# A change to a kernel

A Trainium2 kernel in raw Bass. Each change is traced through the code before it is run; then its result is given, and at the end why.

## The inputs

From the reference program:

~~~python
kernel_name = 'mk_prb_d1_jaxref_r8_83dc16'
~~~

The reference program's inputs, by name, type and shape:

~~~text
L0_attn_hidden_states: float32 [4, 1024, 256]
L0_attn_w_q: float32 [256, 256]
L0_attn_w_k: float32 [256, 256]
L0_attn_w_v: float32 [256, 256]
L0_attn_w_o: float32 [256, 256]
L0_attn_eg_w1: float32 [64, 256]
L0_attn_eg_b1: float32 [64]
L0_attn_eg_w2: float32 [1, 64]
L0_attn_eg_b2: float32 [1]
L0_attn_memory_gate: float32 [16]
L0_attn_fine_memories: float32 [4, 16, 16, 16]
L0_attn_fine_memory_norms: float32 [4, 16, 16]
L0_ffn_gate_weight: float32 [8, 256]
L0_ffn_w_gate: float32 [8, 176, 256]
L0_ffn_w_up: float32 [8, 176, 256]
L0_ffn_w_down: float32 [8, 256, 176]
L0_ffn_sw_gate: float32 [352, 256]
L0_ffn_sw_up: float32 [352, 256]
L0_ffn_sw_down: float32 [256, 352]
~~~

## The kernel

This version passes the check below. Parts that the changes do not touch are left out, as marked.

~~~python
import numpy as np
import concourse.bass as bass
from concourse import mybir
from contextlib import ExitStack
F32 = mybir.dt.float32
F32R = mybir.dt.float32r
BF16 = mybir.dt.bfloat16
I32 = mybir.dt.int32
ALU = mybir.AluOpType
ACT = mybir.ActivationFunctionType
AX = mybir.AxisListType
P = 128
B, SEQ, H = 4, 1024, 256
T = B * SEQ
NTA = T // P
NT = SEQ // P
NS = 2
ST = SEQ // NS
TS = ST // P
KC = H // P
NH, HD, NM = 16, 16, 4
HH = NH // KC
HE = HD + 1
E, F, FS = 8, 176, 352
TOP = 2
FC = F // 2
G1 = H // 4
EPS = 1e-6
LN_EPS = 1e-5
NP = NH // 2
PP = NP // KC
# ... lines 32 to 34 left out
WN = CC + 2 * (NM + 1)
BP = 512 // WN
NB3 = -(-NP // BP)
SF = (P, P, FS - 2 * P)
# ... lines 39 to 44 stand in the diff
WQKV = KC * 3 * H
W_PIECE, Q_PIECE = WUP // B, WQKV // B
D_PIECE = E * 2 * H // B
def places(nc, scope):
    def sb(name, shape, dt=F32):
        return scope.enter_context(nc.sbuf_tensor(name, shape, dt))
    def bank(name):
        return scope.enter_context(nc.psum_tensor(name, [P, 512], F32))
    def sem(name):
        return scope.enter_context(nc.semaphore(name))
# ... lines 55 to 59 left out
def chain(eng, done, before=0):
    links = [0]
    def link(ins):
        links[0] += 1
# ... lines 64 to 70 stand in the diff
        x_in = [sb(f"x_in{u}", [P, NT, H]) for u in range(2)]
        xn = [sb(f"xn{u}", [P, NT, H]) for u in range(2)]
# ... lines 73 to 75 left out
        sd = [sb(f"sd{i}", [P, len(SF), H], F32R) for i in range(2)]
        stage_w = sb("stage_w", [P, W_PIECE + Q_PIECE])
        stage_d = sb("stage_d", [FC, D_PIECE])
# ... lines 79 to 86 stand in the diff
        ln_eps, half_neg, neg = sb("ln_eps", [P, NT]), sb("half_neg", [P, NT]), sb("neg", [P, NT])
        varp, rstd, shift = sb("varp", [P, NT]), sb("rstd", [P, NT]), sb("shift", [P, NT])
        logit = sb("logit", [P, NT, E])
        r_b, r_c = sb("r_b", [P, NT, E]), sb("r_c", [P, NT, E])
        r_s = sb("r_s", [P, TOP, NT, E])
        r_m = sb("r_m", [P, 4, NT])
        mask = sb("mask", [P, NT + 1, E], BF16)
# ... lines 94 to 105 stand in the diff
            taken[buffer] += size
            return part if m is None else part.rearrange("p (n m) -> p n m", m=m)
# ... lines 108 to 111 left out
        blk_first, blk_e, start = (carve("w", NI) for _ in range(3))
# ... lines 113 to 116 left out
        exs = silu[:, 0, 0:TOP * NTA * E].rearrange("p (k t e) -> p k t e", k=TOP, e=E)
        moved = hf[:, 0, 0:TOP * NTA * E].rearrange("p (t e) -> p t e", e=E)
        ps_a = [bank(f"t_a{i}") for i in range(2)]
        ps_g = [bank(f"t_g{i}") for i in range(2)]
        ps_u = [bank(f"t_u{i}") for i in range(2)]
# ... lines 122 to 130 stand in the diff
        s_g, s_u, s_silu, s_gu, s_hh, s_hl, s_y, s_base = (
            sem("t_g"), sem("t_u"), sem("t_silu"), sem("t_gu"), sem("t_hh"), sem("t_hl"), sem("t_y"),
            sem("t_base"))
        s_lgT, s_lg, s_mask, s_pre, s_pos, s_slot = (
            sem("t_lgT"), sem("t_lg"), sem("t_mask"), sem("t_pre"), sem("t_pos"), sem("t_slot"))
        s_tab, s_exp = sem("t_tab"), sem("t_exp")
        s_wh, s_wl, s_dve, s_pool = sem("t_wh"), sem("t_wl"), sem("t_dve"), sem("t_pool")
        POOL_LINKS = 3
        NB = NS * len(SF)
        per_batch = [
            (s_stage, 48), (s_bst[0], 16), (s_bst[1], 16), (s_mv, 1),
# ... lines 142 to 148 stand in the diff
        st_g = flat[0][:, 0:n_g].rearrange("p (k n) -> p k n", k=KC)
        st_u = flat[0][:, n_g:n_g + n_u].rearrange("p (k n) -> p k n", k=KC)
        st_d = flat[1][:, 0:len(SF) * H].rearrange("p (f n) -> p f n", f=len(SF))
# ... lines 152 to 161 left out
        def _(sp):
            def tokens(u, index):
                sp.dma_start(x_in[u][:, :, :], x_tok[bass.ds(index, 1), :, :, :]
                             .rearrange("b p t c -> p (b t) c")).then_inc(s_x[u], 16)
            sp.wait_ge(s_x[0], 16)
            tokens(0, 0)
            sp.dma_start(st_g, d["sg_t"].rearrange("(k p) n -> p k n", p=P)).then_inc(s_sw, 16)
            sp.dma_start(st_u, d["su_t"].rearrange("(k p) n -> p k n", p=P)).then_inc(s_sw, 16)
# ... lines 170 to 181 stand in the diff
                                 ).then_inc(s_stage, 16)
                    sp.dma_start(stage_w[:, W_PIECE:], d["w_qkv"][:, bass.ds((b - 2) * Q_PIECE, Q_PIECE)]
                                 ).then_inc(s_stage, 16)
                    sp.dma_start(stage_d[:, :], d["wd_all"][:, bass.ds((b - 2) * D_PIECE, D_PIECE)]
                                 ).then_inc(s_stage, 16)
                    sp.wait_ge(s_xn, b * NT + NT)
                    sp.dma_start(xn_d[bass.ds(b - 2, 1), :, :, :].rearrange("b p t c -> p (b t) c"),
                                 xn[u][:, :, :]).then_inc(s_xst[u], 16)
# ... lines 190 to 200 stand in the diff
        @block.tensor
        def _(pe):
            pe.wait_ge(s_pro, 1)
# ... lines 204 to 209 stand in the diff
                    for s in range(NS):
                        pe.wait_ge(s_xn, b * NT + (s + 1) * TS)
                        for kc in range(KC):
                            if s:
                                pe.wait_ge(s_xl, b * NS * KC + kc + 1)
                            else:
                                pe.wait_ge(s_lg, b * NS)
                            for j in range(TS):
                                mm = pe.transpose(ps_a[kc][:, j * P:(j + 1) * P],
                                                  xn[u][:, s * TS + j, kc * P:(kc + 1) * P],
                                                  c["ident"][:, :])
                            mm.then_inc(s_xT, 1)
                    def hidden(k):
# ... lines 223 to 225 left out
                        if k % len(SF) == 0:
                            pe.wait_ge(s_xl, b * NS * KC + (s + 1) * KC)
                        pe.wait_ge(s_silu, b * NB + k - 1)
                        if k == 0:
                            pe.wait_ge(s_pos, b)
                        for kc in range(KC):
                            mm = three(pe, ps_g[k % 2][0:rows, :],
                                       [sg[i][:, kc, f * P:f * P + rows] for i in range(2)],
                                       [xT[i][:, kc, sup] for i in range(2)], kc == 0, kc == KC - 1)
                        mm.then_inc(s_g, 1)
                        rows = SF[f]
                        pe.wait_ge(s_gu, b * NB + k - 1)
                        for kc in range(KC):
                            mm = three(pe, ps_u[k % 2][0:rows, :],
                                       [su[i][:, kc, f * P:f * P + rows] for i in range(2)],
                                       [xT[i][:, kc, sup] for i in range(2)], kc == 0, kc == KC - 1)
                        mm.then_inc(s_u, 1)
                    def logits(s):
                        pe.wait_ge(s_silu, b * NB + s * len(SF) + 1)
                        pe.wait_ge(s_xl, b * NS * KC + KC + s + 1)
                        if s:
# ... lines 247 to 253 stand in the diff
                    def down(s):
                        pe.wait_ge(s_hl, b * NB + (s + 1) * len(SF))
# ... lines 256 to 261 stand in the diff
                                           [sd[i][0:SF[f], f, :] for i in range(2)],
                                           f == 0, f == len(SF) - 1)
                            if j % 2:
                                mm.then_inc(s_y, 1)
                    hidden(0)
# ... lines 267 to 274 stand in the diff
                    down(1)
                    pe.wait_ge(s_mask, b + 1)
                    pe.wait_ge(s_silu, b * NB + NB)
                    pe.matmul(ps_g[0][:, 0:(NT + 1) * E], before_bf[:, :],
                              mask[:, :, :], start=True, stop=False)
                    for i in range(NT):
                        mm = pe.matmul(ps_g[0][:, (i + 1) * E:(NT + 1) * E], ones_bf[:, :],
# ... lines 282 to 287 stand in the diff
                act.dma_start(to, source).then_inc(c["s_load"], 16)
# ... lines 289 to 293 left out
            def normed(b, u, stored):
                act.wait_ge(s_rstd, b + 1)
                act.wait_ge(s_xst[u], stored)
# ... lines 297 to 301 left out
            with act.Fori(0, B // 2) as it:
                for u in range(2):
                    b = it * 2 + (2 + u)
                    for s in range(NS):
                        for kc in range(KC):
                            act.wait_ge(s_xT, b * NS * KC + s * KC + kc + 1)
                            act.activation(xT[0][:, kc, s * ST:(s + 1) * ST], ps_a[kc][:, :],
                                           ACT.Copy).then_inc(s_xh, 1)
                    def silu_of(k):
                        s, f = k // len(SF), SF_ORDER[k % len(SF)]
                        act.wait_ge(s_g, b * NB + k + 1)
                        act.wait_ge(s_gu, b * NB + k - 1)
# ... lines 314 to 320 stand in the diff
                        s, f = k // len(SF), SF_ORDER[k % len(SF)]
                        act.wait_ge(s_gu, b * NB + k + 1)
                        act.wait_ge(s_y, b * 2 * NS + 2 * s)
                        act.activation(hT[0][0:SF[f], f, :], hf[0:SF[f], k % 2, :], ACT.Copy).then_inc(s_hh, 1)
                    def logits_out(s):
                        act.wait_ge(s_lgT, b * NS + s + 1)
                        act.wait_ge(s_slot, b)
# ... lines 328 to 338 left out
                    act.wait_ge(s_stage, b * 48 + 48)
                    for part, st, size in pieces:
                        act.activation(w[part][0][:, bass.ds((b - 2) * size, size)], st, ACT.Copy).then_inc(s_wh, 1)
# ... lines 342 to 347 left out
                    normed(b + 1, 1 - u, (it + 1 + u) * 16)
            act.wait_ge(s_slot, B + 2)
            act.wait_ge(s_wl, (B + 2) * 3)
# ... lines 351 to 357 stand in the diff
            dve.memset(ln_eps[:, :], LN_EPS)
            dve.memset(neg[:, :], -1.0)
            dve.memset(half_neg[:, :], -0.5).then_inc(s_neg, 1)
            def norm_stats(b, u, loaded):
                dve.wait_ge(s_x[u], loaded)
                dve.wait_ge(s_xn, b * NT)
                for t in range(NT):
                    ins = dve.bn_stats(stats[:, t, :], x_in[u][:, t, :])
                ins.then_inc(s_st, 1)
                dve.wait_ge(s_st, b + 1)
                dve.memset(tick[:, :], 0.0)
                for t in range(NT):
                    ins = dve.bn_aggr(meanvar[:, t, :], stats[:, t, :])
                ins.then_inc(s_mv, 1)
            norm_stats(2, 0, 32)
            dve.wait_ge(c["s_load"], c["n_load"] * 16)
            dve.tensor_copy(before_bf[:, :], c["before"][:, :]).then_inc(s_pro, 1)
# ... lines 375 to 380 stand in the diff
                    link, links = chain(dve, s_dve, b * TOKEN_LINKS)
                    for s in range(NS):
                        for kc in range(KC):
                            sup = slice(s * ST, (s + 1) * ST)
                            dve.wait_ge(s_xh, b * NS * KC + s * KC + kc + 1)
                            dve.tensor_tensor(xT[1][:, kc, sup], ps_a[kc][:, :],
                                              xT[0][:, kc, sup].bitcast(F32), ALU.subtract).then_inc(s_xl, 1)
                    def rows_of(k):
                        f = SF_ORDER[k % len(SF)]
                        dve.wait_ge(s_silu, b * NB + k + 1)
                        dve.wait_ge(s_u, b * NB + k + 1)
                        dve.wait_ge(s_hl, b * NB + k - 1)
                        dve.tensor_tensor(hf[0:SF[f], k % 2, :], ps_u[k % 2][0:SF[f], :],
                                          silu[0:SF[f], k % 2, :], ALU.mult).then_inc(s_gu, 1)
                    def low(k):
                        f = SF_ORDER[k % len(SF)]
                        dve.wait_ge(s_hh, b * NB + k + 1)
                        dve.tensor_tensor(hT[1][0:SF[f], f, :], hf[0:SF[f], k % 2, :],
                                          hT[0][0:SF[f], f, :].bitcast(F32), ALU.subtract).then_inc(s_hl, 1)
# ... lines 400 to 417 stand in the diff
                        dve.tensor_tensor(w[part][1][:, at], st, w[part][0][:, at].bitcast(F32),
                                          ALU.subtract).then_inc(s_wl, 1)
                    low(4)
                    rows_of(5)
                    low(5)
# ... lines 423 to 454 left out
                    link(dve.tensor_tensor(pos[:, :, :], pos[:, :, :],
                                           c["region"][:, :].unsqueeze(1).broadcast_to([P, NT, E]), ALU.add))
                    dve.tensor_tensor(r_b[:, :, :], r_s[:, 0, :, :], pos[:, :, :], ALU.mult)
                    link(dve.tensor_tensor(r_c[:, :, :], r_s[:, 1, :, :], pos[:, :, :], ALU.mult))
                    dve.tensor_reduce(slot_f[:, 0, :], r_b[:, :, :], AX.X, ALU.add)
                    link(dve.tensor_reduce(slot_f[:, 1, :], r_c[:, :, :], AX.X, ALU.add))
# ... lines 461 to 475 stand in the diff
            link(dve.tensor_copy(count_i[:, :], count_f[:, :]))
            link(dve.tensor_scalar(count_i[:, :], count_i[:, :], 7, None, ALU.logical_shift_right))
# ... lines 478 to 487 left out
            link(dve.tensor_tensor(tmp[:, :, :], oh[:, :, :], per_block(first[:, 0:E]), ALU.mult))
            link(dve.tensor_reduce(blk_first[:, :], tmp[:, :, :], AX.X, ALU.add))
# ... lines 490 to 497 stand in the diff
            digit = [e_f[:, j:j + (passes - 1) * UNROLL + 1:UNROLL] for j in range(UNROLL + 2)]
            link(dve.tensor_copy(pack[:, :], digit[UNROLL + 1]))
            for j in reversed(range(UNROLL + 1)):
# ... lines 501 to 506 stand in the diff
                                   shift_e[:, :].unsqueeze(1).broadcast_to([P, TOP * NTA, E]), ALU.mult))
# ... lines 508 to 510 left out
            link(dve.tensor_scalar(moved_s[:, :], moved_s[:, :], float(2 * P), None, ALU.add))
# ... lines 512 to 523 left out
        def _(pool):
# ... lines 525 to 528 left out
            pool.wait_ge(s_neg, 1)
            def scale_and_shift(b):
                link, links = chain(pool, s_pool, b * POOL_LINKS)
                pool.wait_ge(s_mv, b + 1)
                link(pool.tensor_tensor(varp[:, :], meanvar[:, :, 1], ln_eps[:, :], ALU.add))
# ... lines 534 to 555 stand in the diff
        sb, bank, sem = places(nc, scope)
        xg = [sb(f"xg{i}", [P, H]) for i in range(UNROLL)]
        g_i = [sb(f"g_i{i}", [P, 1], I32) for i in range(UNROLL)]
        xb = [[sb(f"xb{q}{i}", [P, KC, P], F32R) for i in range(2)] for q in range(2)]
        silu = [sb(f"silu2{q}", [P, F]) for q in range(2)]
# ... lines 561 to 565 left out
        ps_h = [bank(f"e_h{q}") for q in range(2)]
# ... lines 567 to 602 stand in the diff
            sp.wait_ge(s_y, SLOTS + 3)
            sp.dma_start(grouped_y[SLOTS:SLOTS + 1, :, :].rearrange("i p c -> p (i c)"), y_sb[0][:, :]
# ... lines 605 to 612 stand in the diff
                for kc in range(KC):
                    mm = pe.transpose(ps_x[q][:, kc * P:(kc + 1) * P], xg[j_buf][:, kc * P:(kc + 1) * P],
                                      c["ident"][:, :])
                mm.then_inc(s_xT, 1)
            pe.wait_ge(s_init, 1)
            for j in range(2):
                pe.wait_ge(s_ga[j], 16)
                transposed(j, j)
            def down(at_dn, n, q):
                pe.wait_ge(s_hl, n - 1)
                pe.wait_ge(s_y, n - 3)
                for f in range(2):
                    cols = bass.ds(at_dn + f * H, H)
                    mm = three(pe, ps_y[q][:, 0:H], [hb[q][i][:, f, :] for i in range(2)],
                               [w["wd"][i][:, cols] for i in range(2)], f == 0, f == 1)
                mm.then_inc(s_dn, 1)
            with pe.Fori(0, SLOTS // UNROLL) as it:
# ... lines 630 to 633 left out
                at = [columns(-2), columns(-1), columns(0)]
                for u in range(UNROLL):
# ... lines 636 to 638 left out
                    pe.wait_ge(s_xl, n + 1)
                    pe.wait_ge(s_h, n - 1)
                    for kc in range(KC):
                        cols = bass.ds(at_up + kc * E * 2 * F, 2 * F)
                        mm = three(pe, ps_up[q][:, 0:2 * F], [xb[q][i][:, kc, :] for i in range(2)],
# ... lines 644 to 651 left out
                    for f in range(2):
                        mm = pe.transpose(ps_h[o][0:FC, f * P:(f + 1) * P], h_sb[o][:, f * FC:(f + 1) * FC],
                                          c["ident"][:, :])
                    mm.then_inc(s_hT, 1)
            word = pe.value_load(c["pack"][0:1, SLOTS // UNROLL:SLOTS // UNROLL + 1],
                                 min_val=0, max_val=E ** (UNROLL + 2) - 1)
# ... lines 658 to 680 left out
        def _(dve):
# ... lines 682 to 684 left out
            for i in range(2):
                ins = (dve.tensor_scalar(hb[0][i][:, :, :], c["ident"][0:FC, :].unsqueeze(1).broadcast_to([FC, 2, P]),
                                       0.0, None, ALU.mult))
            ins.then_inc(s_init, 1)
            for j in range(2):
                dve.wait_ge(s_xh, 5 + j)
                dve.tensor_tensor(xb[j][1][:, :, :], ps_x[j][:, 0:H].rearrange("p (k n) -> p k n", k=KC),
                                  xb[j][0][:, :, :].bitcast(F32), ALU.subtract).then_inc(s_xl, 1)
            def result(n, q, stored):
                dve.wait_ge(s_dn, n - 1)
                dve.wait_ge(s_yst[q], stored)
                dve.tensor_copy(y_sb[q][:, :], ps_y[q][:, 0:H]).then_inc(s_y, 1)
            with dve.Fori(0, SLOTS // UNROLL) as it:
                for u in range(UNROLL):
                    n = it * UNROLL + (u + 4)
                    q, o = u % 2, (u - 1) % 2
                    dve.wait_ge(s_silu, n + 1)
                    dve.wait_ge(s_hT, n - 1)
                    dve.tensor_tensor(h_sb[q][:, :], ps_up[q][:, F:2 * F], silu[q][:, :],
                                      ALU.mult).then_inc(s_h, 1)
                    dve.wait_ge(s_xh, n + 3)
                    dve.tensor_tensor(xb[q][1][:, :, :], ps_x[q][:, 0:H].rearrange("p (k n) -> p k n", k=KC),
                                      xb[q][0][:, :, :].bitcast(F32), ALU.subtract).then_inc(s_xl, 1)
# ... lines 708 to 711 left out
            result(SLOTS + 4, 0, SLOTS * 8 + 16)
        @block.gpsimd
        def _(pool):
            for signal, count in start_at:
# ... lines 716 to 738 stand in the diff
    fill = {t: [] for t in range(NT)}
# ... lines 740 to 777 left out
NR = 8
RING = [x for x in ATT_ORDER if x[0] not in ("weights", "split", "fine")]
TURN = {use: n for n, use in enumerate(RING)}
def attention_phase(nc, d, c, w):
    with ExitStack() as scope:
        sb, bank_, sem = places(nc, scope)
        x_in = c["x_in"]
# ... lines 785 to 813 left out
        prod, part = sb("prod", [P, NP, NM, 2 * HD]), sb("part", [P, NP, 2, 2 * HD])
# ... lines 815 to 827 left out
        s_dve, s_pool = sem("a_dve"), sem("a_pool")
        s_tick, s_qtot = sem("a_tick"), sem("a_qtot")
        s_ga = [sem(f"a_ga{i}") for i in range(4)]
        s_x = c["s_x"]
# ... lines 832 to 837 left out
        s_xh, s_xl, s_v = sem("a_xh"), sem("a_xl"), sem("a_v")
        s_elu, s_elu_used, s_sq, s_sk = sem("a_elu"), sem("a_elu_used"), sem("a_sq"), sem("a_sk")
        s_ph, s_pl, s_st = ({what: sem(f"a_{n}_{what}") for what in ("q", "k")} for n in ("ph", "pl", "st"))
        s_first = {what: sem(f"a_first_{what}") for what in ("q", "k")}
        s_with = sem("a_with")
        s_mem, s_zero = sem("a_mem"), sem("a_zero")
# ... lines 844 to 849 left out
        DVE_LINKS, POOL_LINKS = 78, 25
# ... lines 851 to 885 left out
        def use_bank(pe, b, item, items):
# ... lines 887 to 893 left out
            for k, bb in before:
# ... lines 895 to 897 left out
                at = read_count(bb + off, name, m, j)
# ... lines 899 to 924 left out
        def _(sp):
            def fetch(b):
                sp.dma_start(x_in[:, :, :], x_src[bass.ds(b - 1, 1), :, :, :].rearrange("b p t c -> p (b t) c")
                             ).then_inc(s_x, 16)
# ... lines 929 to 963 left out
        def _(pe):
            pe.wait_ge(s_ones, 1)
            for m in range(KC):
                mm = pe.matmul(ring[NR - 1][:, 0:NM], ones[:, :], c["norms"][:, m, :],
# ... lines 968 to 970 left out
            def walk(b, items):
                for item in items:
# ... lines 973 to 978 left out
                    if what == "xT":
                        pe.wait_ge(s_x, bb * 16 + 16)
                        for i in range(TS):
                            mm = pe.transpose(ps[:, i * P:(i + 1) * P],
                                              x_in[:, n * TS + i, j * P:(j + 1) * P], c["ident"][:, :])
                    elif what in ("q", "k"):
                        pe.wait_ge(s_xl, bb * NS * KC + (n + 1) * KC)
                        for kc in range(KC):
                            at = kc * 3 * H + (what == "k") * H + j * P
                            mm = three(pe, ps[:, :], [w["wqkv"][i][:, at:at + P] for i in range(2)],
# ... lines 989 to 1133 left out
        def _(dve):
# ... lines 1135 to 1177 left out
            def walk(b, items):
                link, links = chain(dve, s_dve, b * DVE_LINKS)
                for what, off, n, j in items:
# ... lines 1181 to 1200 left out
                    elif what in ("q", "k"):
# ... lines 1202 to 1216 left out
                        if (what, n, j) == ("q", NS - 1, KC - 1):
                            dve.tensor_tensor(qtot[:, :], qsum[:, :, 0], qsum[:, :, 1], ALU.add).then_inc(s_qtot, 1)
                            dve.wait_ge(s_qtot, bb + 1)
                            for m in range(KC):
                                ins = dve.tensor_scalar(qmean[:, m, :], ones[:, :], qtot[:, m:m + 1], 1.0 / SEQ,
# ... lines 1222 to 1291 left out
                    elif what == "state":
# ... lines 1293 to 1298 left out
                        ins = dve.tensor_tensor(kv[:, :, :].rearrange("p k (h e) -> p k h e", e=HE),
# ... lines 1300 to 1309 left out
                    elif what == "fine":
                        if j == 0:
                            dve.wait_ge(s_att, b * NT + t)
                        half = slice(j * PP, (j + 1) * PP)
# ... lines 1314 to 1324 left out
        def _(pool):
# ... lines 1326 to 1336 left out
            def walk(b, items):
# ... lines 1338 to 1345 left out
                def fetch(t):
                    pool.wait_ge(s_tick, b * NT + t)
                    pool.tensor_tensor(tick_a[:, :], c["lane"][:, :], c["lane"][:, :],
                                       ALU.add).then_inc(s_tick, 1)
                    for k in range(TOP):
                        pool.indirect_dma_start(
                            yg[t % 4][:, k, :], None, d["grouped_y"],
                            bass.IndirectOffsetOnAxis(ap=from_b[:, k, t:t + 1], axis=0)).then_inc(s_ga[t % 4], 16)
# ... lines 1354 to 1374 left out
                assert links[0] == POOL_LINKS, links[0]
            over_batches(pool, walk)
def build(nc, d):
    with ExitStack() as scope:
# ... lines 1379 to 1387 stand in the diff
                loads.append((t[:, :, :], d[name].rearrange("(k p) n -> p k n", p=P)))
# ... lines 1389 to 1391 left out
        c["from"], c["cw"] = sb("from_row", [P, TOP, NTA], I32), sb("cw", [P, TOP, NTA])
        c["x_in"], c["s_x"] = sb("xn_in", [P, NT, H]), sem("a_x")
        w = {"wqkv": [sb(f"wqkv{i}", [P, WQKV], F32R) for i in range(2)]}
        with ExitStack() as experts:
# ... lines 1396 to 1401 stand in the diff
            tokens_phase(nc, d, c, w)
            experts_phase(nc, d, c, w)
        attention_phase(nc, d, c, w)
def kernel(**inputs):
# ... lines 1406 to 1408 left out
    part = np.arange(P)
# ... lines 1410 to 1416 left out
    arrays = {
# ... lines 1418 to 1436 left out
        "causal": np.triu(np.ones((P, P), np.float32)),
        "hi_of": np.stack([(part // 64 == k) & (part // HD % 4 < 2) for k in range(2)], 1).astype(np.float32),
        "lo_of": np.stack([(part // 64 == k) & (part // HD % 4 == 2) for k in range(2)], 1).astype(np.float32),
        "same_head": (part[:, None] // HD == np.arange(HH)[None, :]).astype(np.float32),
# ... lines 1441 to 1454 stand in the diff
    build(nc, d)
    r = _run(nc, [{"in_" + k: v for k, v in arrays.items()}], core_ids=[0])
    return r.results[0]["out"].reshape(B, SEQ, H)
~~~

## The check

Each version is built for the chip and then run in the instruction-level simulator with its race detector on. The run must end, and the outputs must be finite and agree with the reference within bounds. A version can fail by a data race, a semaphore race, a deadlock, NaN or inf, wrong values, a read of memory that it has not written, or a refusal by the build. The simulator fills memory that was never written with NaN and refuses most reads of bytes that still belong to an earlier tile. The race detector takes semaphore waits and drains, with what follows from them, as order. Queue order serves between TensorE's matmuls and transposes, except in the row-tile case below; on another engine it does not order a compute instruction's write after an earlier compute instruction's read, whatever the distance. It also counts as data races, when nothing orders them, two engines on one PSUM bank and 32-partition quadrant, reads included; two matmuls from different row tiles of one tiling mode into one bank and quadrant; and two Pool instructions in which different Q7 cores both read or both write the same 16 partitions, the cores being counted from each operand's start partition. A wait on an engine's compute instruction covers its earlier compute instructions. Most reads of SBUF or PSUM bytes last written under another tensor's name are refused, padding included.

## Change 1, to the kernel above

~~~diff
--- before.py
+++ after.py
@@ -39,6 +39,8 @@
 SF_ORDER = (2, 0, 1)
 NBLK = TOP * T // P + E - 1
 UNROLL = 4
+COLS = E * T // P
+HALF = TOP * NT // 2
 SLOTS = -(-(NBLK + 1) // UNROLL) * UNROLL
 NI = SLOTS + 8
 WUP = KC * E * 2 * F
@@ -64,7 +66,7 @@
         ins.then_inc(done, 1)
         eng.wait_ge(done, before + links[0])
     return link, links
-TOKEN_LINKS = 15
+TOKEN_LINKS = 17
 def tokens_phase(nc, d, c, w):
     with ExitStack() as scope:
         sb, bank, sem = places(nc, scope)
@@ -79,8 +81,7 @@
         silu = sb("silu1", [P, 2, ST])
         hf = sb("hf", [P, 2, ST])
         hT = [sb(f"hT{i}", [P, len(SF), ST], F32R) for i in range(2)]
-        base_sb = c["x_in"][:, :, :].rearrange("p (s t) c -> p s t c", s=NS)
-        logitT = sb("logitT", [P, ST])
+        base_sb = [t[:, :, :].rearrange("p (s t) c -> p s t c", s=NS) for t in x_in]
         stats = sb("stats", [P, NT, 6])
         meanvar = sb("meanvar", [P, NT, 2])
         tick, tick_p, tick_s = sb("tick", [P, 1]), sb("tick_p", [P, 1]), sb("tick_s1", [P, 1])
@@ -94,12 +95,15 @@
         ones_bf, before_bf = sb("ones_bf", [P, P], BF16), sb("before_bf", [P, P], BF16)
         pos = sb("pos", [P, NT, E])
         slot_f = sb("slot_f", [P, TOP, NT])
-        number = [sb(f"number{u}", [P, NT], I32) for u in range(2)]
-        zeros = sb("zeros", [P, E * T // P], I32)
-        slot_i = [sb(f"slot_i{u}", [P, TOP, NT], I32) for u in range(2)]
+        slot_i = sb("slot_i", [P, TOP * NT], I32)
+        slot_col, slot_row = sb("slot_col", [P, TOP * NT], I32), sb("slot_row", [P, TOP * NT], I32)
+        at_col, at_row = sb("at_col", [P, TOP * NT]), sb("at_row", [P, TOP * NT])
+        spare = c["x_in"][:, :, :].rearrange("p t c -> p (t c)").bitcast(BF16)
+        in_row = spare[:, 0:HALF * 2 * P].rearrange("p (i r n) -> p i r n", i=HALF, r=2)
+        in_col = spare[:, HALF * 2 * P:HALF * (2 * P + COLS)].rearrange("p (i n) -> p i n", i=HALF)
         count_i = sb("count_i", [P, E], I32)
         taken = {"x": 0, "w": 0}
-        old = {"x": x_in[1][:, :, :].rearrange("p t n -> p (t n)"), "w": stage_w[:, :]}
+        old = {"x": xn[1][:, :, :].rearrange("p t n -> p (t n)"), "w": stage_w[:, :]}
         def carve(buffer, n, m=None):
             size = n * (m or 1)
             part = old[buffer][:, taken[buffer]:taken[buffer] + size]
@@ -122,9 +126,9 @@
         ps_y = [bank(f"t_y{i}") for i in range(2)]
         s_const, s_sw, s_swh, s_swl, s_pro = (
             sem("t_const"), sem("t_sw"), sem("t_swh"), sem("t_swl"), sem("t_pro"))
-        s_stage, s_tick, s_zero, s_listed, s_neg = (
-            sem("t_stage"), sem("t_tick"), sem("t_zero"), sem("t_listed"), sem("t_neg"))
-        s_x, s_xst, s_sc = ([sem(f"t_{n}{u}") for u in range(2)] for n in ("x", "xst", "sc"))
+        s_stage, s_neg = sem("t_stage"), sem("t_neg")
+        s_hot, s_put, s_list = sem("t_hot"), sem("t_put"), sem("t_list")
+        s_x, s_xst = ([sem(f"t_{n}{u}") for u in range(2)] for n in ("x", "xst"))
         s_bst = [sem(f"t_bst{s}") for s in range(NS)]
         s_st, s_mv, s_rstd, s_xn = sem("t_st"), sem("t_mv"), sem("t_rstd"), sem("t_xn")
         s_xT, s_xh, s_xl = sem("t_xT"), sem("t_xh"), sem("t_xl")
@@ -142,7 +146,7 @@
             (s_rstd, 1), (s_xn, NT), (s_xT, NS * KC), (s_xh, NS * KC), (s_xl, NS * KC), (s_g, NB),
             (s_u, NB), (s_silu, NB), (s_gu, NB), (s_hh, NB), (s_hl, NB), (s_y, 2 * NS), (s_base, 2 * NS),
             (s_lgT, NS), (s_lg, NS), (s_mask, 1), (s_pre, 1), (s_pos, 1), (s_slot, 1), (s_wh, 3),
-            (s_wl, 3), (s_st, 1), (s_tick, 1), (s_dve, TOKEN_LINKS), (s_pool, POOL_LINKS)]
+            (s_wl, 3), (s_st, 1), (s_hot, 2), (s_put, 2), (s_list, 2), (s_dve, TOKEN_LINKS), (s_pool, POOL_LINKS)]
         per_pass = [(s[u], n) for s, n in ((s_x, 16), (s_xst, 16)) for u in range(2)]
         flat = [xn[u][:, :, :].rearrange("p t n -> p (t n)") for u in range(2)]
         n_g, n_u = KC * (FS + E), KC * FS
@@ -170,12 +174,11 @@
             sp.dma_start(st_d[:, 0:2, :], d["sd_t"][0:2 * P, :].rearrange("(f p) n -> p f n", p=P)
                          ).then_inc(s_sw, 16)
             sp.dma_start(st_d[0:SF[2], 2, :], d["sd_t"][2 * P:FS, :]).then_inc(s_sw, 16)
-            sp.wait_ge(s_zero, 1)
-            sp.dma_start(d["lists"].rearrange("(p n) c -> p (n c)", p=P), zeros[:, :]).then_inc(s_listed, 16)
             with sp.Fori(0, B // 2) as it:
                 for u in range(2):
                     b = it * 2 + (2 + u)
-                    sp.wait_ge(s_base, b * 2 * NS)
+                    for s in range(NS):
+                        sp.wait_ge(s_bst[s], b * 16)
                     tokens(1 - u, (b - 1) % B)
                     sp.wait_ge(s_wl, b * 3)
                     sp.dma_start(stage_w[:, 0:W_PIECE], d["w_up"][:, bass.ds((b - 2) * W_PIECE, W_PIECE)]
@@ -190,11 +193,10 @@
                     for s in range(NS):
                         sp.wait_ge(s_base, b * 2 * NS + 2 * (s + 1))
                         sp.dma_start(base_d[bass.ds((b - 2) * NS + s, 1), :, :, :]
-                                     .rearrange("s p t c -> p (s t) c"), base_sb[:, s, :, :]
+                                     .rearrange("s p t c -> p (s t) c"), base_sb[u][:, s, :, :]
                                      ).then_inc(s_bst[s], 16)
             for u in range(2):
                 sp.wait_ge(s_xst[u], (B // 2 + 1) * 16)
-                sp.wait_ge(s_sc[u], B // 2 * 16 * TOP * NT)
             for s in range(NS):
                 sp.wait_ge(s_bst[s], (B + 2) * 16)
             sp.wait_ge(c["s_load"], c["n_load"] * 16)
@@ -204,6 +206,13 @@
             pe.wait_ge(s_swl, len(shared))
             pe.wait_ge(s_swh, len(shared))
             pe.wait_ge(c["s_load"], c["n_load"] * 16)
+            def put(b, half):
+                pe.wait_ge(s_hot, b * 2 + half + 1)
+                for i in range(HALF):
+                    for part in range(2):
+                        mm = pe.matmul(ps_y[half][:, 0:COLS], in_row[:, i, part, :], in_col[:, i, :],
+                                       start=(i == 0 and part == 0), stop=(i == HALF - 1 and part == 1))
+                mm.then_inc(s_put, 1)
             with pe.Fori(0, B // 2) as it:
                 for u in range(2):
                     b = it * 2 + (2 + u)
@@ -247,7 +256,7 @@
                             pe.wait_ge(s_lg, b * NS + s)
                         for j in range(TS):
                             mm = pe.matmul(ps_a[s][:, j * E:(j + 1) * E],
-                                           logitT[SF[2]:SF[2] + E, j * P:(j + 1) * P],
+                                           silu[SF[2]:SF[2] + E, s, j * P:(j + 1) * P],
                                            c["ident"][SF[2]:SF[2] + E, SF[2]:SF[2] + E],
                                            start=True, stop=True)
                         mm.then_inc(s_lgT, 1)
@@ -256,6 +265,8 @@
                         for j in range(TS):
                             if j % 2 == 0:
                                 pe.wait_ge(s_base, b * 2 * NS + 2 * s + j // 2 - 1)
+                                if s == 0:
+                                    pe.wait_ge(s_list, (b - 1) * 2 + j // 2 + 1)
                             for f in range(len(SF)):
                                 mm = three(pe, ps_y[j // 2][:, (j % 2) * H:(j % 2 + 1) * H],
                                            [hT[i][0:SF[f], f, j * P:(j + 1) * P] for i in range(2)],
@@ -267,8 +278,10 @@
                     hidden(1)
                     logits(0)
                     hidden(2)
+                    put(b - 1, 0)
                     hidden(3)
                     hidden(4)
+                    put(b - 1, 1)
                     logits(1)
                     down(0)
                     hidden(5)
@@ -282,6 +295,9 @@
                                        mask[:, i, :].unsqueeze(1).broadcast_to([P, NT - i, E]),
                                        start=False, stop=(i == NT - 1))
                     mm.then_inc(s_pre, 1)
+            pe.wait_ge(s_base, (B + 2) * 2 * NS)
+            for half in range(2):
+                put(B + 1, half)
         @block.scalar
         def _(act):
             for to, source in c["loads"]:
@@ -314,7 +330,7 @@
                         ins = act.activation(silu[0:SF[f], k % 2, :], ps_g[k % 2][0:SF[f], :], ACT.Silu)
                         if f == 2:
                             act.wait_ge(s_lgT, b * NS + s)
-                            ins = act.activation(logitT[SF[2]:SF[2] + E, :],
+                            ins = act.activation(silu[SF[2]:SF[2] + E, k % 2, :],
                                                  ps_g[k % 2][SF[2]:SF[2] + E, :], ACT.Copy)
                         ins.then_inc(s_silu, 1)
                     def high(k):
@@ -351,7 +367,7 @@
             act.activation(ex[:, :, :], c["dist"][:, :, :], ACT.Exp).then_inc(s_exp, 1)
         @block.vector
         def _(dve):
-            dve.memset(zeros[:, :], 0).then_inc(s_zero, 1)
+            dve.memset(c["lists"][:, :], 0)
             dve.memset(ones_bf[:, :], 1.0)
             dve.memset(mask[:, NT, :], 0.0)
             dve.memset(c["run"][:, :], 0.0)
@@ -375,6 +391,10 @@
             for n, (st, parts) in enumerate(shared):
                 dve.wait_ge(s_swh, n + 1)
                 dve.tensor_tensor(parts[1], st, parts[0].bitcast(F32), ALU.subtract).then_inc(s_swl, 1)
+            def listed(b, half):
+                dve.wait_ge(s_put, b * 2 + half + 1)
+                dve.wait_ge(s_list, b * 2 + half)
+                dve.tensor_tensor(c["lists"][:, :], ps_y[half][:, 0:COLS], c["lists"][:, :], ALU.add).then_inc(s_list, 1)
             with dve.Fori(0, B // 2) as it:
                 for u in range(2):
                     b = it * 2 + (2 + u)
@@ -400,18 +420,22 @@
                     def residual(s):
                         for j in range(2):
                             dve.wait_ge(s_y, b * 2 * NS + 2 * s + j + 1)
-                            dve.wait_ge(s_bst[s], b * 16)
                             t = s * TS + 2 * j
-                            dve.tensor_tensor(base_sb[:, s, 2 * j:2 * j + 2, :],
+                            dve.tensor_tensor(base_sb[u][:, s, 2 * j:2 * j + 2, :],
                                               ps_y[j][:, :].rearrange("p (t n) -> p t n", n=H),
                                               x_in[u][:, t:t + 2, :], ALU.add).then_inc(s_base, 1)
                     rows_of(0)
                     rows_of(1)
                     low(0)
+                    rows_of(2)
+                    low(1)
                     norm_stats(b + 1, 1 - u, it * 16 + (32 + 16 * u))
-                    for k in range(2, 5):
-                        rows_of(k)
-                        low(k - 1)
+                    listed(b - 1, 0)
+                    rows_of(3)
+                    low(2)
+                    rows_of(4)
+                    low(3)
+                    listed(b - 1, 1)
                     for n, (part, st, size) in enumerate(pieces):
                         at = bass.ds((b - 2) * size, size)
                         dve.wait_ge(s_wh, b * 3 + n + 1)
@@ -461,15 +485,19 @@
                     dve.tensor_copy(c["slots"][:, :, bass.ds((b - 2) * NT, NT)], slot_f[:, :, :])
                     for k in range(TOP):
                         dve.tensor_copy(c["picks"][:, k, bass.ds((b - 2) * NT, NT), :], r_s[:, k, :, :])
-                    dve.wait_ge(s_sc[u], it * 16 * TOP * NT)
-                    dve.tensor_copy(number[u][:, :], c["number"][:, bass.ds((b - 2) * NT, NT)])
-                    dve.tensor_copy(slot_i[u][:, :, :], slot_f[:, :, :]).then_inc(s_slot, 1)
+                    link(dve.tensor_copy(slot_i[:, :], slot_f[:, :, :].rearrange("p k t -> p (k t)")))
+                    dve.tensor_scalar(slot_col[:, :], slot_i[:, :], 7, None, ALU.logical_shift_right)
+                    link(dve.tensor_scalar(slot_row[:, :], slot_i[:, :], P - 1, None, ALU.bitwise_and))
+                    dve.wait_ge(s_hot, b * 2)
+                    dve.tensor_copy(at_col[:, :], slot_col[:, :])
+                    dve.tensor_copy(at_row[:, :], slot_row[:, :]).then_inc(s_slot, 1)
                     assert links[0] == TOKEN_LINKS, links[0]
             link, links = chain(dve, s_tab)
             dve.wait_ge(s_slot, B + 2)
             dve.wait_ge(s_base, (B + 2) * 2 * NS)
             dve.wait_ge(s_wl, (B + 2) * 3)
             dve.wait_ge(s_hl, (B + 2) * NB)
+            dve.wait_ge(s_xst[1], (B // 2 + 1) * 16)
             def per_block(x):
                 return x.unsqueeze(1).broadcast_to([P, NI, E])
             link(dve.tensor_scalar(count_f[:, :], c["run"][:, :], float(P - 1), None, ALU.add))
@@ -490,8 +518,7 @@
             link(dve.tensor_reduce(blk_e[:, :], ge[:, :, :], AX.X, ALU.add))
             link(dve.tensor_scalar(blk_e[:, :], blk_e[:, :], -1.0, None, ALU.add))
             link(dve.tensor_tensor(start[:, :], blk[:, :], blk_first[:, :], ALU.subtract))
-            link(dve.tensor_scalar(start[:, :], start[:, :], float(P), None, ALU.mult))
-            link(dve.scalar_tensor_tensor(start[:, :], blk_e[:, :], float(T), start[:, :], ALU.mult, ALU.add))
+            link(dve.scalar_tensor_tensor(start[:, :], blk_e[:, :], float(T // P), start[:, :], ALU.mult, ALU.add))
             link(dve.memset(e_f[:, 0:2], 0.0))
             link(dve.tensor_copy(e_f[:, 2:NI + 2], blk_e[:, :]))
             passes = NI // UNROLL
@@ -501,6 +528,9 @@
                 link(dve.scalar_tensor_tensor(pack[:, :], pack[:, :], float(E), digit[j], ALU.mult, ALU.add))
             link(dve.tensor_copy(c["pack"][:, :], pack[:, :]))
             link(dve.tensor_copy(c["start"][:, :], start[:, :]))
+            listed(B + 1, 0)
+            listed(B + 1, 1)
+            dve.wait_ge(s_list, (B + 2) * 2)
             link(dve.scalar_tensor_tensor(shift_e[:, :], first[:, 0:E], float(P), c["region"][:, :],
                                           ALU.mult, ALU.subtract))
             link(dve.tensor_tensor(moved[:, :, :], c["picks"][:, :, :, :].rearrange("p k t e -> p (k t) e"),
@@ -534,22 +564,25 @@
                 link(pool.tensor_tensor(rstd[:, :], varp[:, :], half_neg[:, :], ALU.pow))
                 link(pool.tensor_tensor(shift[:, :], meanvar[:, :, 0], neg[:, :], ALU.mult))
                 pool.tensor_tensor(shift[:, :], shift[:, :], rstd[:, :], ALU.mult).then_inc(s_rstd, 1)
+            def one_hot(b, half):
+                pool.wait_ge(s_put, b * 2 + half)
+                for i in range(HALF):
+                    n = half * HALF + i
+                    for part, value in enumerate((c["lane"][:, 0:1], c["tile_at"][:, bass.ds((b - 2) * NT + i, 1)])):
+                        pool.tensor_scalar(in_row[:, i, part, :], c["iota"][:, 0:P], at_row[:, n:n + 1], value,
+                                           ALU.is_equal, ALU.mult)
+                    ins = pool.tensor_scalar(in_col[:, i, :], c["iota"][:, :], at_col[:, n:n + 1], None,
+                                             ALU.is_equal)
+                ins.then_inc(s_hot, 1)
             scale_and_shift(2)
-            pool.wait_ge(s_listed, 16)
             with pool.Fori(0, B // 2) as it:
                 for u in range(2):
                     b = it * 2 + (2 + u)
                     scale_and_shift(b + 1)
                     pool.wait_ge(s_slot, b + 1)
                     pool.wait_ge(c["s_load"], c["n_load"] * 16)
-                    pool.wait_ge(s_tick, b)
-                    pool.tensor_tensor(tick_p[:, :], c["lane"][:, :], c["lane"][:, :],
-                                       ALU.add).then_inc(s_tick, 1)
-                    for t in range(NT):
-                        for k in range(TOP):
-                            pool.indirect_dma_start(
-                                d["lists"], bass.IndirectOffsetOnAxis(ap=slot_i[u][:, k, t:t + 1], axis=0),
-                                number[u][:, t:t + 1], None).then_inc(s_sc[u], 16)
+                    for half in range(2):
+                        one_hot(b, half)
 TABLE_LINKS = 0
 def experts_phase(nc, d, c, w):
     with ExitStack() as scope:
@@ -567,36 +600,24 @@
         ps_y = [bank(f"e_y{q}") for q in range(2)]
         s_tab, s_init = sem("e_tab"), sem("e_init")
         tick_s = sb("tick_s", [P, 1])
-        tick_e = sb("tick_e", [P, 1])
         s_ga = [sem(f"e_ga{i}") for i in range(UNROLL)]
-        s_tick = sem("e_tick")
-        s_gi = [sem(f"e_gi{i}") for i in range(UNROLL)]
+        s_gi = sem("e_gi")
         s_xT, s_xh, s_xl = sem("e_xT"), sem("e_xh"), sem("e_xl")
         s_up, s_silu, s_h, s_hT, s_hh, s_hl = (
             sem("e_up"), sem("e_silu"), sem("e_h"), sem("e_hT"), sem("e_hh"), sem("e_hl"))
         s_dn, s_y, s_yst = sem("e_dn"), sem("e_y"), [sem(f"e_yst{q}") for q in range(2)]
-        start_at = [(s_tick, 4), (s_xT, 4), (s_xh, 4), (s_xl, 4), (s_up, 4), (s_silu, 4), (s_h, 4),
+        start_at = [(s_gi, 4), (s_xT, 4), (s_xh, 4), (s_xl, 4), (s_up, 4), (s_silu, 4), (s_h, 4),
                     (s_hT, 3), (s_hh, 3), (s_hl, 3), (s_dn, 2), (s_y, 2)]
         grouped_y = d["grouped_y"].rearrange("(i p) c -> i p c", p=P)
         block = scope.enter_context(nc.Block())
         @block.sync
         def _(sp):
-            def numbers(j, buf):
-                at = sp.value_load(c["start"][0:1, j], min_val=0, max_val=E * T - P)
-                sp.dma_start(g_i[buf][:, :], d["lists"][bass.ds(at, P), :]).then_inc(s_gi[buf], 16)
-            for j in range(UNROLL):
-                numbers(slice(j, j + 1), j)
-            for j in range(UNROLL, UNROLL + 2):
-                sp.wait_ge(s_ga[j % UNROLL], 16)
-                numbers(slice(j, j + 1), j % UNROLL)
             sp.dma_start(c["x_in"][:, :, :], d["xn"][0:NT * P, :].rearrange("(t p) c -> p t c", p=P)
                          ).then_inc(c["s_x"], 16)
             with sp.Fori(0, SLOTS // UNROLL) as it:
                 for u in range(UNROLL):
                     n = it * UNROLL + (u + 4)
                     q = u % 2
-                    sp.wait_ge(s_ga[(u + 2) % UNROLL], it * 16 + (16 if u < 2 else 32))
-                    numbers(bass.ds(n + 2, 1), (u + 2) % UNROLL)
                     sp.wait_ge(s_y, n - 1)
                     sp.dma_start(grouped_y[bass.ds(n - 4, 1), :, :].rearrange("i p c -> p (i c)"),
                                  y_sb[q][:, :]).then_inc(s_yst[q], 16)
@@ -605,8 +626,6 @@
                          ).then_inc(s_yst[0], 16)
             for q in range(2):
                 sp.wait_ge(s_yst[q], 16 + 8 * SLOTS + (16 if q == 0 else 0))
-            for i in range(UNROLL):
-                sp.wait_ge(s_gi[i], 16 * (SLOTS // UNROLL + 1 + (i < 2)))
         @block.tensor
         def _(pe):
             def transposed(j_buf, q):
@@ -716,23 +735,22 @@
                 pool.sem_inc(signal, count)
             for signal in s_yst:
                 pool.sem_inc(signal, 16)
-            def fetch(buf, seen, loaded):
-                pool.wait_ge(s_gi[buf], loaded)
-                pool.wait_ge(s_tick, seen - 1)
-                pool.tensor_tensor(tick_e[:, :], c["lane"][:, :], c["lane"][:, :],
-                                   ALU.add).then_inc(s_tick, 1)
+            def fetch(j, buf, seen):
+                at = pool.value_load(c["start"][0:1, j], min_val=0, max_val=COLS - 1)
+                pool.tensor_copy(g_i[buf][:, :], c["lists"][:, bass.ds(at, 1)]).then_inc(s_gi, 1)
+                pool.wait_ge(s_gi, seen)
                 pool.indirect_dma_start(xg[buf][:, :], None, d["xn"],
                                         bass.IndirectOffsetOnAxis(ap=g_i[buf][:, :], axis=0)
                                         ).then_inc(s_ga[buf], 16)
             for j in range(UNROLL + 1):
                 if j == UNROLL:
                     pool.wait_ge(s_xT, 5)
-                fetch(j % UNROLL, 5 + j, 16 + 16 * (j // UNROLL))
+                fetch(slice(j, j + 1), j % UNROLL, 5 + j)
             with pool.Fori(0, SLOTS // UNROLL) as it:
                 for u in range(UNROLL):
                     n = it * UNROLL + (u + 4)
                     pool.wait_ge(s_xT, n + 2)
-                    fetch((u + 1) % UNROLL, n + 6, it * 16 + (32 if u < UNROLL - 1 else 48))
+                    fetch(bass.ds(n + 1, 1), (u + 1) % UNROLL, n + 6)
             for i in range(UNROLL):
                 pool.wait_ge(s_ga[i], 16 * (SLOTS // UNROLL + 1 + (i < 1)))
 def attention_order():
@@ -1379,9 +1397,8 @@
         sb, _, sem = places(nc, scope)
         c = {name: sb(name, list(shape)) for name, shape in (
             ("ident", (P, P)), ("before", (P, P)), ("causal", (P, P)), ("same_head", (P, HH)), ("hi_of", (P, 2)), ("lo_of", (P, 2)), ("rank_e", (P, E)), ("region", (P, E)), ("blk_row", (P, NI)),
-            ("lane", (P, 1)), ("wo", (P, KC, H)), ("w1", (P, KC, G1)), ("b1", (G1, 1)), ("w2", (G1, 1)),
+            ("lane", (P, 1)), ("tile_at", (P, NTA)), ("iota", (P, COLS)), ("wo", (P, KC, H)), ("w1", (P, KC, G1)), ("b1", (G1, 1)), ("w2", (G1, 1)),
             ("b2", (P, 1)), ("gate", (P, NH)), ("norms", (P, KC, NM)))}
-        c["number"] = sb("number", [P, NTA], I32)
         loads = []
         for name, t in c.items():
             if len(t.shape) == 3:
@@ -1396,6 +1413,7 @@
             sb, _, _ = places(nc, experts)
             c["picks"], c["dist"] = sb("picks", [P, TOP, NTA, E]), sb("dist", [P, NTA, E])
             c["slots"], c["run"] = sb("slots", [P, TOP, NTA]), sb("run", [P, E])
+            c["lists"] = sb("lists", [P, COLS], I32)
             c["start"], c["pack"] = sb("start_i", [P, NI], I32), sb("pack_i", [P, NI // UNROLL], I32)
             w["wb"] = [sb(f"wb{i}", [P, WUP], F32R) for i in range(2)]
             w["wd"] = [sb(f"wd{i}", [FC, E * 2 * H], F32R) for i in range(2)]
@@ -1441,14 +1459,14 @@
         "rank_e": np.broadcast_to(np.arange(E, 0, -1).astype(np.float32), (P, E)),
         "region": np.broadcast_to((np.arange(E) * T).astype(np.float32), (P, E)),
         "blk_row": np.broadcast_to(np.arange(NI).astype(np.float32), (P, NI)),
-        "number": (np.arange(NTA)[None, :] * P + part[:, None]).astype(np.int32),
+        "tile_at": np.broadcast_to((np.arange(NTA) * P).astype(np.float32), (P, NTA)),
+        "iota": np.broadcast_to(np.arange(COLS).astype(np.float32), (P, COLS)),
         "lane": part.astype(np.float32).reshape(P, 1),
     }
     nc = _bacc.Bacc("TRN2", target_bir_lowering=False, num_devices=1)
     arrays = {k: np.ascontiguousarray(v) for k, v in arrays.items()}
     d = {k: nc.dram_tensor("in_" + k, v.shape, mybir.dt.from_np(v.dtype), kind="ExternalInput").ap()
          for k, v in arrays.items()}
-    d["lists"] = nc.dram_tensor("d_lists", (E * T, 1), I32, kind="Internal").ap()
     for name, rows in (("xn", T), ("base", T), ("grouped_y", (SLOTS + 1) * P)):
         d[name] = nc.dram_tensor("d_" + name, (rows, H), F32, kind="Internal").ap()
     d["out"] = nc.dram_tensor("out", (T, H), F32, kind="ExternalOutput").ap()
~~~

### Trace

1. The hunks, in order.
 - Constants: COLS = 8·4096/128 = 256, HALF = 2·8/2 = 8. TOKEN_LINKS goes 15 to 17.
 - `base_sb` moves from `c["x_in"]` into `x_in[u]`. `logitT` is dropped.
 - `slot_i`, `slot_col`, `slot_row`, `at_col`, `at_row` are [P,16]. `in_row` and `in_col` are BF16 views of `c["x_in"]`. The "x" carve moves to `xn[1]`.
 - Semaphores `s_hot`, `s_put`, `s_list` replace `s_tick`, `s_zero`, `s_listed`, `s_sc`. `per_batch` gains 2 for each.
 - SP: the lists clear is removed and the token load waits on `s_bst`. PE: `put` is added on `ps_y[half]`, `logits` reads `silu`, and `down` waits on `s_list`.
 - ACT: logits are copied into `silu`. DVE: `memset(c["lists"])`, `listed`, reordered rows, slot splitting, a tail wait on `s_xst[1]`, and start in columns.
 - Pool: `one_hot` replaces the scatter. Experts: `fetch` takes a column of `c["lists"]`. Host: `tile_at` and `iota` are added.

2. Does the view fit? `c["x_in"]` is 8·256 = 2048 fp32, or 4096 BF16 per partition. `in_row` takes 8·2·128 = 2048 and `in_col` takes 8·256 = 2048. The sum is 4096 exactly, so no access leaves the tensor.

3. Is `base_sb[u]` in `x_in[u]` safe? The residual reads and writes the same elements in one instruction. At b=3 SP runs `tokens(0, ...)` after `sp.wait_ge(s_bst[s], b * 16)`, value 48. With a start of 32, that means both base stores of b=2 have landed. `norm_stats` and the normalisation of that buffer come earlier in the chain. Closed by the `s_bst` wait.

4. Do logits in `silu` survive? f=2 comes at k=0 and k=3, so k%2 is 0 and 1, which matches `silu[..., s, ...]`. Slot 0 is next written by k=2, after `act.wait_ge(s_g, ...)` for that hidden block. PE issues `logits(0)` before `hidden(2)`, and TensorE matmuls complete in program order. Slot 1 is likewise protected by `hidden(5)` after `logits(1)`. No clash here.

5. Link count: the added `link(...)` calls are the `slot_i` copy and the `slot_row` split, so 15+2 = 17. This agrees.

6. Is the carve into `xn[1]` safe? Its transposes precede `s_xT`, `s_xh` and `s_xl`, all passed by DVE. The store is covered by `dve.wait_ge(s_xst[1], (B // 2 + 1) * 16)` = 48. The last normalisation, b+1=6, goes to `xn[0]`. Closed.

7. Start values of the new semaphores. The seeding lines are left out. Surviving waits imply twice the `per_batch` number: `norm_stats(2,...)` waits `s_xn` at 2·NT, PE waits `s_pos` at 2, and the tail waits `s_slot` at 6 after four increments. On that rule `s_hot`, `s_put` and `s_list` begin at 4. For `s_hot` this matches the tail: 4 plus 8 increments is 12, which `put(B + 1, 1)` awaits.

8. First trip, b=2, on PE. After `hidden(2)` it calls `put(b - 1, 0)` = `put(1, 0)`, whose wait is `pe.wait_ge(s_hot, b * 2 + half + 1)` = 3. The start value 4 passes it. `put(1, 1)` waits for 4 and also passes. There is no batch 1, and nothing guards these calls in the first trip.

9. Who has written `in_row` and `in_col` by then? The printed writer is `one_hot`, first called as `one_hot(2, 0)` after `pool.wait_ge(s_slot, b + 1)` = 3. That increment ends DVE's chain for b=2, through `pos`, which depends on `s_pre`. PE raises `s_pre` after both `put` calls of the same trip. So `one_hot(2, 0)` comes after `put(1, 0)` and `put(1, 1)` on every schedule.

10. Does anything else write `c["x_in"]` first? It is allocated after the constant load list is formed, so `loads` does not fill it. Its former token-phase writer, the residual, now writes `x_in[u]`. The DMA from `d["xn"]` comes in the expert phase. The added memset covers `c["lists"]` only. `spare`, `in_row` and `in_col` are new names, so no unchanged line can use them. The first matmul, `in_row[:, 0, 0, :]` by `in_col[:, 0, :]`, therefore reads memory never written.

11. Could a different start value avoid it? With `s_hot` below 3, PE would stop before `s_pre`, while Pool waits for `s_slot`, so it would deadlock. The bytes are unwritten in either case.

12. `s_put` in the first trip: `put(1, 0)` takes it from 4 to 5, yet `listed(1, 0)` waits for `b * 2 + half + 1` = 3. That is already met. DVE's read of `ps_y[0]` is then not ordered with the PE write. In a middle trip, b=4, `put(3, 0)` makes 9 while `listed(3, 0)` waits for 7, so the same gap stands. At the end `put(5, 1)` gives 14 and `listed(5, 1)` waits for 12. `down(0)` waits on `s_list` at 3 and 4 for b=2, also met at the start. This is a data race on the bank, resting on the inferred start of 4. A start of 2 would make these counts exact but would not cure step 10.

13. Which comes first in the run? DVE reaches `listed(1, 0)` after `low(1)` and the whole of `norm_stats(3, ...)`. PE reaches `put(1, 0)` directly after `hidden(2)`. The unwritten operands are thus probably read before the unordered PSUM access.

14. Remaining places. Token numbers are exact: lane is at most 127, and tile bases are multiples of 128 up to 3968, which BF16 holds. Half selects k, i selects t, and `tile_at` uses the same t. PSUM output is 256 fp32, inside a 2 KiB bank. Pool operands are all SBUF. `fetch` waits on `s_gi` after its Pool copy, starting at 5 from a seed of 4. The table column limit is 255.

15. Ranking. The read of never-written `in_row` and `in_col` in the first trip holds on every schedule and comes early. The `s_put`/`s_list` race comes behind it. NaN spreading from the same operands would be its other face. The forecast is a failure by reading unwritten memory.

Verdict before the run: it reads memory that it has not written, or goes out of bounds (chance of passing: 4 in 100).

### Result

The version read memory that it had not written, or went out of bounds.

~~~text
RuntimeError: Attempt to read data for sbuf tensor xn_in (id: 27) accessed memory that's uninitialized
~~~

## Trying a fix

Steps 8 to 10 found it: xn_in is c["x_in"], the tensor under in_row and in_col, which put(1, 0) multiplies before one_hot(2, 0) fills it. Zeroing spare ahead of s_pro makes the two early calls add nothing. Step 12's likely count slip in s_put and s_list needs start 2.

~~~diff
--- before.py
+++ after.py
@@ -147,5 +147,5 @@
             (s_u, NB), (s_silu, NB), (s_gu, NB), (s_hh, NB), (s_hl, NB), (s_y, 2 * NS), (s_base, 2 * NS),
             (s_lgT, NS), (s_lg, NS), (s_mask, 1), (s_pre, 1), (s_pos, 1), (s_slot, 1), (s_wh, 3),
-            (s_wl, 3), (s_st, 1), (s_hot, 2), (s_put, 2), (s_list, 2), (s_dve, TOKEN_LINKS), (s_pool, POOL_LINKS)]
+            (s_wl, 3), (s_st, 1), (s_hot, 2), (s_put, 1), (s_list, 1), (s_dve, TOKEN_LINKS), (s_pool, POOL_LINKS)]
         per_pass = [(s[u], n) for s, n in ((s_x, 16), (s_xst, 16)) for u in range(2)]
         flat = [xn[u][:, :, :].rearrange("p t n -> p (t n)") for u in range(2)]
@@ -369,4 +369,5 @@
         def _(dve):
             dve.memset(c["lists"][:, :], 0)
+            dve.memset(spare[:, :], 0.0)
             dve.memset(ones_bf[:, :], 1.0)
             dve.memset(mask[:, NT, :], 0.0)
~~~

PE waits for s_pro, raised after the memset, and Pool overwrites the zeros only after s_slot. With s_put at 2, put(1, 0) makes the 3 that listed(1, 0) awaits, and one_hot(2, 0) gets its 4 from put(1, 1); s_list ends at 12, the tail's count. The main risk is that per_batch likely serves only as doubled start values; another use in a left-out line, or a second hidden fault, would break this. A pass is more likely than not. Chance of passing: 71 in 100.

The patched version deadlocked.

~~~text
DeadlockException: Deadlock detected!
simulate(): machine quiescent with 42 timeline(s) still parked — deadlock:
  core 0 I-1292: parked on SemWait { wait: SyncWait { sync_type: semaphore, id: 129, ant_name: Some("t_hh"), wait_mode: sem_ge_reg, wait_value: None, wait_reg: Some("DVE_tmp_1277") }, receive_overhead_ns: 7 }
  core 0 I-1294: parked on DeviceAcquire { device: Engine { engine: DVE, component: WAIT_STAGE }, role: OTHER, parts: DeviceParts { mask: 65535, mode: 0 } }
  core 0 I-1906: parked on SemWait { wait: SyncWait { sync_type: semaphore, id: 138, ant_name: Some("t_slot"), wait_mode: sem_ge_reg, wait_value: None, wait_reg: Some("Pool_tmp_1889") }, receive_overhead_ns: 8 }
  core 0 I-420: parked on DeviceAcquire { device: Engine { engine: PE, component: WAIT_STAGE }, role: OTHER, parts: DeviceParts { mask: 65535, mode: 0 } }
[cut]
~~~

### A second try, on top of the first

The read of unwritten xn_in is gone, and a deadlock now shows. The printed part of the message, which is cut, parks DVE on t_hh, PE in its wait stage and Pool on t_slot. t_hh is s_hh: DVE's low(3) awaits ACT's high(3), which likely keeps the printed s_y wait for s = 1, b * 4 + 2. That count needs both halves of down(0). At j = 2 down(0) awaits s_list at (b - 1) * 2 + 2, from listed(b - 1, 1), which the change put behind low(3): a ring. Pool's s_slot follows at the end of DVE's trip. A start of 4 for s_list would have met that wait too early; 2 is exact and exposed the order. The repair must issue listed(b - 1, 1) before low(3). Dropping down's wait instead would let PE overwrite ps_y[1] unread.

~~~diff
--- before.py
+++ after.py
@@ -436,6 +436,6 @@
                     low(2)
                     rows_of(4)
+                    listed(b - 1, 1)
                     low(3)
-                    listed(b - 1, 1)
                     for n, (part, st, size) in enumerate(pieces):
                         at = bass.ds((b - 2) * size, size)
~~~

listed(b - 1, 1) needs put(b - 1, 1), which PE issues after hidden(4) and before down(0). hidden(4) needs only earlier rows and silu blocks, and one_hot(b - 1, 1) needs only put(b - 1, 0), so nothing there depends on low(3). The ring opens at that edge, and listed(b - 1, 0) already precedes it. Counts and space stay as they are. The left-out order of the ACT calls, or a race later in the run, remains the risk; a pass is likelier than not. Chance of passing: 77 in 100.

The patched version passed the check.

The read of unwritten bytes and the deadlock are both gone, and the check passes; the patched version was not run on a chip. The patch cures the faults and gives up only an order: `low(3)` now waits behind `listed(b - 1, 1)`. The body of `high(k)`, with its `s_y` wait, is printed; the code that doubles the start values and the order of the ACT calls are left out, so the tries inferred them. The pass fits both. The memset and the start values were only run together, while the swap is the sole difference between the deadlocked version and the one that passed.

## Why change 1 failed

The deciding rule comes from the check: a plain matmul may not read bytes never written, even for a product that nobody wants. Before the change no PE stage worked a batch behind, and the views did not exist; the residual wrote `c["x_in"]` before its store read it.

A chip would be harmed: products of leftover bits are added to `c["lists"]`, which later index the token gather (not run).

The second rule is that the start value of each new semaphore has to equal what the missing earlier trips would have raised, less what the phantom calls of the first trip raise themselves. `s_put` and `s_list` are raised twice by batch 1's calls, so they start at 2, while `s_hot`, with no phantom `one_hot`, starts at 4.

The third is that an in-order engine may not place a wait ahead of an instruction which that wait needs through other engines. The surplus of 2 in `s_list` kept that ring open before the first patch.

The trace in hindsight. Steps 8 to 10 decided it, and they hold. Steps 7, 8 and 12 rest on the left-out seeding lines; the passing run with `(s_put, 1), (s_list, 1)` supports step 12's start of 2. Step 13's order was a guess; the result shows the unwritten read reported first. Step 12 left out two things. With a start of 4, `one_hot(2, 1)` waits for only 5 while the phantom puts already make 6, so it can overwrite the views before `put(2, 0)` reads them. And a start of 2 alone exposes the `low(3)` ring, as the first try's run showed; the patched version opens it.

To carry over. When a loop is pipelined by calling a stage for b - 1, run the first trip: check that its operands hold written, harmless data, and that each new semaphore's seed fits the number of that stage's phantom calls as well as its real ones. Once the counts are exact, walk each engine's order again, since a surplus count can hide a deadlock.
